# A change to a kernel

A Trainium2 kernel in raw Bass. Each change is traced through the code before it is run; then its result is given, and at the end why.

## The inputs

The reference program's inputs, by name, type and shape:

~~~text
x: float32 [2, 2048, 512]
ctx_2048: float32 [2, 154, 1024]
L0_attn_Wqkv: float32 [512, 1536]
L0_attn_bqkv: float32 [1536]
L0_attn_Wproj: float32 [512, 512]
L0_attn_bproj: float32 [512]
L0_attn_mapping: int32 [2048]
L0_xattn_Wq: float32 [512, 1024]
L0_xattn_Wkv: float32 [1024, 2048]
L0_xattn_null_kv: float32 [2, 64]
L0_xattn_Wout: float32 [1024, 512]
L0_xattn_ln_scale: float32 [512]
L0_xattn_ln_bias: float32 [512]
L0_ffn_Wr: float32 [512, 8]
L0_ffn_br: float32 [8]
L0_ffn_W1: float32 [8, 512, 512]
L0_ffn_b1: float32 [8, 512]
L0_ffn_W2: float32 [8, 512, 512]
L0_ffn_b2: float32 [8, 512]
~~~

## The kernel

This version passes the check below. Parts that the changes do not touch are left out, as marked.

~~~python
import concourse.bass as bass
from concourse import mybir
from concourse.alu_op_type import AluOpType as ALU
from contextlib import ExitStack
F32 = mybir.dt.float32
F32R = mybir.dt.float32r
BF16 = mybir.dt.bfloat16
I32 = mybir.dt.int32
ACT = mybir.ActivationFunctionType
AX = mybir.AxisListType
P = 128
B, M, D = 2, 2048, 512
# ... lines 13 to 16 left out
KD = D // P
# ... lines 18 to 51 left out
def product(pe, out, lhs, rhs, first, last):
    (lh, ll), (rh, rl) = lhs, rhs
    pe.matmul(out, lh, rh, start=first, stop=False)
    pe.matmul(out, lh, rl, start=False, stop=False)
    return pe.matmul(out, ll, rh, start=False, stop=last)
def decoder_kernel(nc, x, ctx, wqkv, bqkv, wproj, bproj, mapping, wq2, wkv2, null_kv, wout, ln_scale, ln_bias,
# ... lines 58 to 66 left out
    with ExitStack() as keep:
        def sb(name, shape, dt=F32, stack=keep):
            return stack.enter_context(nc.sbuf_tensor(name, shape, dt))
# ... lines 70 to 73 left out
        def retire(pool):
            assert pool is nc.gpsimd
# ... lines 76 to 78 left out
        banks = keep.enter_context(nc.psum_tensor("bank", [P, 8, 512], F32))
        bank = [banks[:, n, :] for n in range(8)]
# ... lines 81 to 112 left out
        with nc.Block() as block:
            stage_a = ExitStack()
            with stage_a:
# ... lines 116 to 128 left out
                with ExitStack() as st:
# ... lines 130 to 135 left out
                    tail = self_attention(nc, block, sem, retire, lambda *a: sb(*a, stack=st), late, banks, x_rows, x_tiles, x1_tiles, ident, head_mask,
# ... lines 137 to 140 left out
            with ExitStack() as st:
                tail = cross_attention(nc, block, sem, retire, lambda *a: sb(*a, stack=st), lay, tail, banks, x1_tiles, out_tiles, slots_dram, slot_tiles,
# ... lines 143 to 147 left out
def setup(nc, block, sem, sb, bank, x_rows, ctx, wqkv, bqkv, wproj, bproj, mapping, wkv2, null_kv, ln_scale, ln_bias, wr, br,
# ... lines 149 to 213 left out
    CR = 3 * 2
# ... lines 215 to 390 left out
    def _(dve):
# ... lines 392 to 403 left out
        def turn(r):
            dve.wait_ge(turned_high, r + 1)
            src = bank[TURN_BANKS[r % 4]][:, :].rearrange("p (k t) -> p k t", k=4)
            if r < CR:
                part = slice(4 * (r % 2), 4 * (r % 2) + 4)
                cols = slice((r // 2) * P, (r // 2 + 1) * P) if r < 4 else slice(2 * P, 2 * P + 64)
                high, low = ct_h[:, part, cols], ct_l[:, part, cols]
                src = src if r < 4 else src[:, :, 0:64]
                if r >= 4:
                    dve.tensor_tensor(ct_h[:, part, 2 * P + 64:3 * P], src, high.bitcast(F32), ALU.subtract)
            else:
                part = (slice(None), slice(None), slice(((r - CR) % 4) * P, ((r - CR) % 4 + 1) * P))
                high, low = (a[part] for a in xkt[(r - CR) // 4])
            dve.tensor_tensor(low, src, high.bitcast(F32), ALU.subtract).then_inc(turned_low, 1)
# ... lines 418 to 517 left out
    def _(pe):
# ... lines 519 to 544 left out
        for n in range(NC):
            if n > 0:
                pe.wait_ge(raw_low, n + 1)
            for c in range(HB if n < KB else 3):
                evicted(m)
                for k in range(KC):
# ... lines 551 to 554 left out
                    if n < KB:
                        w = [a[:, n % 2, k, c * P:(c + 1) * P] for a in (wc_h, wc_l)]
                        last = product(pe, bank[2 + m % 3][:, 0:CTX_COLS], w,
                                       [a[:, k, 0:CTX_COLS] for a in (ct_h, ct_l)], k == 0, k == KC - 1)
                    elif c < 2:
                        t = [a[:, k, c * P:(c + 1) * P] for a in (ct_h, ct_l)]
                        last = product(pe, bank[2 + m % 3][:, 0:CB], t,
                                       [a[:, n % 2, k, :] for a in (wc_h, wc_l)], k == 0, k == KC - 1)
                    else:
                        for a in (wc_h, wc_l):
                            last = pe.matmul(bank[2 + m % 3][:, 0:CB], ct_h[:, k, 2 * P:3 * P], a[:, n % 2, k, :],
                                             start=k == 0 and a is wc_h, stop=k == KC - 1 and a is wc_l)
# ... lines 567 to 579 left out
        for c in range(KD):
            evicted(m)
            for k in range(KD):
                w = [a[:, k, c * P:(c + 1) * P] for a in wkv_a[0]]
                last = product(pe, bank[2 + m % 3][:, :], w, [a[:, k, :] for a in (xkt_h, xkt_l)], k == 0,
# ... lines 585 to 589 left out
        for n in range(4):
# ... lines 591 to 593 left out
            for k in range(KD):
                t = [a[:, k, n * P:(n + 1) * P] for a in (xkt_h, xkt_l)]
                last = product(pe, bank[5 + n % 2][:, :], t, [a[:, k, :] for a in wkv_a[1]], k == 0, k == KD - 1)
# ... lines 597 to 603 left out
def self_attention(nc, block, sem, retire, sb, late, banks, x_rows, x_tiles, x1_tiles, ident, head_mask, minus_half, bproj_b, wq_h, wq_l,
                   wp_h, wp_l, bq_col, k1, v1, idx_all, head_pick, head_spread, less, seg_tab, wq2, wout, lay, floor, early, k2, big_h,
                   big_l, tiles, turned_h, turned_l, wide):
    xg, xt_h, xt_l = tiles, turned_h, turned_l
# ... lines 608 to 637 left out
    s_banks, a_banks = banks[:, 0:4, 0:P], banks[:, 0:4, P:2 * P]
    sum_bank, r_bank, o_bank = banks[:, 4, :], banks[:, 4, :], banks[:, 5, :]
    x_bank, q_bank = ([banks[:, 6, :], banks[:, 7, :]] for _ in range(2))
# ... lines 641 to 645 left out
    e_banks = banks[:, 0:2, :]
    v_bank = [banks[:, 5, :], banks[:, 4, :]]
# ... lines 648 to 757 left out
    def _(act):
# ... lines 759 to 768 left out
        def xt_copy(i, k):
            act.wait_ge(s["x_turned"], G * i + k + 1)
            act.activation(xt_h[:, :, k * P:(k + 1) * P], columns(x_bank[k % 2][:, :]), ACT.Copy)\
# ... lines 772 to 825 left out
        def late_keys(c):
            act.wait_ge(late["kv_done"], late["made"] + c + 1)
            act.activation(k1[:, c, NSEG:2 * NSEG, :],
                           banks[:, 2 + (late["made"] + c) % 3, :].rearrange("p (s k) -> p s k", s=NSEG), ACT.Identity,
# ... lines 830 to 860 left out
    def _(dve):
# ... lines 862 to 886 left out
        def xt_copy(i, k):
            dve.wait_ge(s["x_high"], G * i + k + 1)
            dve.tensor_tensor(xt_l[:, :, k * P:(k + 1) * P], columns(x_bank[k % 2][:, :]),
                              xt_h[:, :, k * P:(k + 1) * P].bitcast(F32), ALU.subtract)\
# ... lines 891 to 999 left out
        def late_split(a, high, low):
            dve.wait_ge(late["raw_high"], late["splits"] - 1 + a)
            dve.tensor_tensor(low[:, :, :], late["raw"][:, a, :].rearrange("p (k n) -> p k n", k=KD),
                              high[:, :, :].bitcast(F32), ALU.subtract).then_inc(late["raw_low"], 1)
# ... lines 1004 to 1046 left out
    def _(pe):
# ... lines 1048 to 1054 left out
        def queries(i, c, begin=0, end=KD):
# ... lines 1056 to 1060 left out
            for k in range(begin, end):
                last = product(pe, q_bank[c % 2][:, :],
                               [a[:, k, c * P:(c + 1) * P] for a in ((big_h, big_l) if i == NG else (wq_h, wq_l))],
                               [a[:, k, :] for a in (xt_h, xt_l)], k == 0, k == KD - 1)
# ... lines 1065 to 1107 left out
        def project(n, begin=0, end=KD):
# ... lines 1109 to 1111 left out
            for c in range(begin, end):
                last = product(pe, o_bank[:, :], [a[:, n % 2, c, :] for a in (at_h, at_l)],
# ... lines 1114 to 1169 left out
        def late_keys(c):
            m = late["made"] + c
            pe.wait_ge(late["kv_evac"], m - 2 + late["evicted"] - late["made"] - KD)
            for k in range(KD):
                last = product(pe, banks[:, 2 + m % 3, :], [a[:, k, c * P:(c + 1) * P] for a in late["wkv"][0]],
                               [a[:, k, :] for a in late["xt"]], k == 0, k == KD - 1)
            last.then_inc(late["kv_done"], 1)
        def late_values(n):
# ... lines 1178 to 1180 left out
            for k in range(KD):
                last = product(pe, v_bank[n % 2], [a[:, k, n * P:(n + 1) * P] for a in late["xt"]],
# ... lines 1183 to 1197 left out
        for c in range(1, KD):
            queries(0, c)
        scores(0, 0)
        for i in range(NG):
            first(i, G * i)
            middle(i, 1, G * i + 1)
            middle(i, 2, G * i + 2)
            last(i, G * i + 3)
        first_scores(0)
        project(NT - 1)
        queries(NG, 6)
        first_scores(1)
        queries(NG, 7)
    return dict(normed=s["normed"], x1_made=s["x1_made"], q_evac=s["q_evac"], e_done=s["e_done"], e_max=s["e_max"],
                e_padded=s["e_padded"], e_exp=s["e_exp"], e_recip=s["e_recip"],
                e_scaled=s["e_scaled"], wo_raw=wo_raw, wo_loaded=wo_loaded, wo_high=s["wo_high"], wo_low=s["wo_low"])
def cross_attention(nc, block, sem, retire, sb, lay, late, banks, x1_tiles, out_tiles, slots_dram, slot_tiles, w1, w2, ident, upper,
                    ones, minus_half, rev, token_int, token_f, lns_b, lnb_b, br_b, wr_sb, k2, v2_main, v2_rest, early,
                    wq_h, wq_l, xn, xt_h, xt_l, qt, rows):
    (neg_top, total, recip), prob, wo_h, wo_l = early
    sb("b_prob_place", [P, 2, PS, PAIR])
    pt = sb("b_pt", [P, 4 + H2, P])
    ws = sb("b_ws", [P, D])
    sb("b_wo_place", [P, 2, KI, D])
    flat = prob[:, :, :, :].rearrange("p a j k -> p a (j k)")
    ot_h, ot_l = sb("b_ot_h", [P, KI, P], F32R), sb("b_ot_l", [P, KI, P], F32R)
    yt = sb("b_yt", [P, KD, P])
    kinds = ("x", "w", "y")
    stats = {k: sb(f"b_{k}_stats", [P, 6]) for k in kinds}
    mv = {k: sb(f"b_{k}_mv", [P, 2]) for k in kinds[:2]}
    var_eps = sb("b_var", [P, 3])
    var_eps = {k: var_eps[:, j:j + 1] for j, k in enumerate(kinds)}
    rstd = {k: sb(f"b_{k}_rstd", [P, G if k == "y" else 1]) for k in kinds}
    neg_wr = sb("b_neg_wr", [P, E])
    merge = sb("b_merge", [P, E])
    logit = sb("b_logit", [P, G, E])
    q_e, onehot = sb("b_q_e", [P, G, E]), sb("b_onehot", [P, G, E])
    p_e, r_e = q_e, onehot
    before = sb("b_before", [P, G + 1, E])
    routing = sb("b_routing", [P, 6, G])
    c4 = {k: routing[:, j, :] for j, k in enumerate(("top4", "sum4", "gate4", "rank4", "pos4", "slot4"))}
    counts = sb("b_counts", [P, 2, G, E])
    slot_idx = sb("b_slot_idx", [P, G], I32)
    names = ("padded wr_summed wr_negated wr_padded parted parts_kept x_loaded0 x_loaded1 x_loaded2 x_loaded3 x_normed x_turned "
             "x_high x_low q_done q_evac s_done s_max s_exp s_recip s_scaled pt_turned pt_evac pt_evac_act o_done "
             "ot_high ot_low w_done w_evac w_centred xr_biased x2_made y_turned y_evac l_done l_evac l_ready "
             "route_step route_exp counted counts_read routed scattered expert_high expert_low first_normed "
             "first_turned first_high first_low numbered placed mine_normed mine_high mine_low").split()
    s = {n: sem("b_" + n) for n in names}
    xr_loaded = [sem(f"b_xr_loaded{k}") for k in range(2 * G)]
    x2_stored = [sem(f"b_x2_stored{k}") for k in range(2 * G)]
    first_rows = [sem(f"b_first_rows{k}") for k in range(G)]
    expert_loaded = [sem("b_expert_loaded0"), sem("b_expert_loaded1")]
    ln = {k: {n: sem(f"b_{k}_{n}") for n in ("stats", "aggr", "eps", "rstd")} for k in kinds}
    s_banks, pt_bank, w_bank, q_bank, xy_bank = banks[:, 0:2, :], *(banks[:, k, :] for k in (2, 3, 4, 5))
    ot_bank = (banks[:, 6, :], banks[:, 7, :])
    NB = NG // B
    HERE = {0: 0, 1: 1, 2: 4, 3: 6}
    BATCHES = [(G * g, G) for g in range(NG - 1)] + [(NT - G, G - 1), (NT - 1, 1)]
    LAST = len(BATCHES) - 1
    STEPS = [21 + c for _, c in BATCHES[:LAST - 1]] + [23, 16]
    BASE = [sum(STEPS[:r]) for r in range(len(BATCHES))]
    TOPS, CHOSEN, READY = 2, 6, 14
    SENT = [16 * sum(c for _, c in BATCHES[:r]) for r in range(len(BATCHES) + 1)]
    new_raw = qt[:, 0, :, :].rearrange("p c t -> p (c t)").rearrange("p (a n) -> p a n", a=2)
    new_h, new_l = (a[:, :, :].rearrange("p k n -> p (k n)").rearrange("p (m n) -> p m n", m=2) for a in (wq_h, wq_l))
    half = 4 * KI * G * P
    mine, numbers = lay("b_mine", [P, D], F32, "wide", half), lay("b_numbers", [P, CAP], F32, "wide", half + 8 * D)
    mine_h, mine_l = lay("b_mine_h", [P, D], F32R, "wide", half + 16 * D), lay("b_mine_l", [P, D], F32R, "wide", half + 20 * D)
    numbers_i = lay("b_numbers_i", [P, CAP], I32, "wide", half + 24 * D)
    picked = lay("b_picked", [P, CAP], F32R, "wide", half + 28 * D)
    def run(step):
        for i in range(NG + 1):
            for t in range(G):
                step(i, t, G * i + t)
    def there(i):
        return 0 <= i < NG
    def tiled(n):
        return 0 <= n < NT
    def quartered(n):
        return 0 < n < NT - G - 2
    def deferred(i, t):
        return t == 3 and there(i + 1)
    first_banks = [banks[:, k, :] for k in (1, 4, 6, 7)]
    def wo_part(a, u):
        return a[:, 2 * u:2 * u + 2, :]
    def row(n):
        return rows[:, n // G % 2, n % G, 0:D]
    @block.sync
    def _(sp):
        def load_rows(i):
            need(sp, s["scattered"], SENT[max(i - 1, 0)])
            for m in range(G * i, G * (i + 1)):
                need(sp, x2_stored[m % (2 * G)], 16 * (m // (2 * G)))
                sp.dma_start(row(m), x1_tiles[:, m, :]).then_inc(xr_loaded[m % (2 * G)], 16)
        def step(i, t, n):
            if n == NT - G - 1:
                need(sp, s["s_done"], NS * n)
                for m, w in enumerate((w1, w2)):
                    sp.dma_start(new_raw[:, m, :].rearrange("p (k n) -> p k n", k=KD),
                                 w[0, :, :].rearrange("(k p) n -> p k n", p=P)).then_inc(expert_loaded[m], 16)
            if tiled(n - 2):
                need(sp, s["x2_made"], n - 1)
                sp.dma_start(out_tiles[:, n - 2, :], row(n - 2)).then_inc(x2_stored[(n - 2) % (2 * G)], 16)
            if t == 0 and there(i + 2):
                for k in range(G):
                    need(sp, s["x_turned"], G * i + k + 1)
                    sp.dma_start(xn[:, k, :], x1_tiles[:, G * (i + 2) + k, :]).then_inc(s[f"x_loaded{k}"], 16)
            if t == 3 and there(i + 1):
                load_rows(i + 1)
        load_rows(0)
        run(step)
        sp.wait_ge(s["scattered"], SENT[LAST])
        for k in range(G):
            sp.wait_ge(x2_stored[k], 16 * NT // (2 * G))
            sp.dma_start(rows[:, 0, k, :], slot_tiles[:, k, :]).then_inc(first_rows[k], 16)
        for k in range(G, 2 * G):
            sp.wait_ge(x2_stored[k], 16 * NT // (2 * G))
    @block.gpsimd
    def _(pool):
        def power(kind, count):
            hold(pool, ln[kind]["eps"], count)
            k = (count - 1) % G if kind == "y" else 0
            pool.tensor_tensor(rstd[kind][:, k:k + 1], var_eps[kind][:, :], minus_half[:, 0:1], ALU.pow)\
                .then_inc(ln[kind]["rstd"], 1)
        def add_bias(n):
            hold(pool, xr_loaded[n % (2 * G)], 16 * (n // (2 * G) + 1))
            pool.tensor_tensor(row(n), row(n), lnb_b[:, :], ALU.add).then_inc(s["xr_biased"], 1)
        def scatter(r, begin=0, end=G):
            first, c = BATCHES[r]
            hold(pool, s["routed"], r + 1)
            for m in range(first + begin, first + min(end, c)):
                pool.indirect_dma_start(out=slots_dram, out_offset=bass.IndirectOffsetOnAxis(
                    ap=slot_idx[:, m % G:m % G + 1], axis=0), in_=rows[:, m // G % 2, m % G, :], in_offset=None)\
                    .then_inc(s["scattered"], 16)
        def step(i, t, n):
            if t == 3 and 0 < i < NG - 1:
                scatter(i - 1)
            if t == 1 and there(i + 2):
                power("x", n)
            if n == NT - 1:
                hold(pool, s["s_done"], NS * (NT - 1))
                pool.iota(numbers_i[:, :], pattern=[[1, CAP]], base=-T, channel_multiplier=0)\
                    .then_inc(s["numbered"], 1)
                add_bias(n)
                scatter(i - 1, 0, G - 1)
                power("w", n)
                power("y", n - 1)
                scatter(i - 1, G - 1)
                return
            if n == NT:
                power("y", n - 1)
                scatter(LAST - 1)
                power("w", n)
                return
            if tiled(n - 2):
                power("y", n - 1)
            if n == NT + 1:
                for k in range(G):
                    hold(pool, first_rows[k], 16)
                scatter(LAST)
            if tiled(n):
                add_bias(n)
            if not deferred(i, t) and tiled(n - 1):
                power("w", n)
            if t and there(i + 2):
                power("x", n + 1)
# ... lines 1365 to 1372 left out
    def _(act):
# ... lines 1374 to 1391 left out
        def xt_copy(i, k):
            need(act, s["x_turned"], G * (i - 1) + k + 1)
            act.activation(xt_h[:, :, k * P:(k + 1) * P],
# ... lines 1395 to 1417 left out
        def first_norm(k):
            act.wait_ge(first_rows[k], 16)
            act.activation(xn[:, k, :], rows[:, 0, k, 0:D], ACT.Identity, bias=rows[:, 0, k, D + 2:D + 3],
                           scale=rows[:, 0, k, D + 3:D + 4]).then_inc(s["first_normed"], 1)
# ... lines 1422 to 1473 left out
        def step(i, t, n):
# ... lines 1475 to 1481 left out
            if n == NT:
# ... lines 1483 to 1497 left out
                for k in range(KD):
                    need(act, s["first_turned"], k + 1)
                    act.activation(xt_h[:, k, :], first_banks[k], ACT.Copy).then_inc(s["first_high"], 1)
# ... lines 1501 to 1551 left out
    def _(dve):
# ... lines 1553 to 1582 left out
        def xt_copy(i, k):
            need(dve, s["x_high"], G * (i - 1) + k + 1)
            dve.tensor_tensor(xt_l[:, :, k * P:(k + 1) * P],
                              (q_bank if k % 2 else xy_bank).rearrange("p (k t) -> p k t", k=KD),
                              xt_h[:, :, k * P:(k + 1) * P].bitcast(F32), ALU.subtract)\
# ... lines 1588 to 1778 left out
        def first_rest(k):
            need(dve, s["first_high"], k + 1)
            dve.tensor_tensor(xt_l[:, k, :], first_banks[k], xt_h[:, k, :].bitcast(F32), ALU.subtract)\
                .then_inc(s["first_low"], 1)
# ... lines 1783 to 1826 left out
        def expert_split(k):
            m, cols = k // 4, slice(k % 4 * 512, k % 4 * 512 + 512)
            need(dve, s["expert_high"], k + 1)
            dve.tensor_tensor(new_l[:, m, cols], new_raw[:, m, cols], new_h[:, m, cols].bitcast(F32),
                              ALU.subtract).then_inc(s["expert_low"], 1)
# ... lines 1832 to 1971 left out
    def _(pe):
# ... lines 1973 to 2018 left out
        def queries(i, c, first=0, end=KD):
# ... lines 2020 to 2022 left out
            for k in range(first, end):
                last = product(pe, q_bank, [a[:, k, c * P:(c + 1) * P] for a in (wq_h, wq_l)],
                               [a[:, k, :] for a in (xt_h, xt_l)], k == 0, k == KD - 1)
            if end == KD:
                last.then_inc(s["q_done"], 1)
        def output(n, first, end):
# ... lines 2029 to 2034 left out
            for c in range(first, end):
                w = 2 * (c % 4) + c // 4
                last = product(pe, w_bank, [a[:, c, :] for a in (ot_h, ot_l)],
# ... lines 2038 to 2094 left out
        def turn_first(k):
            need(pe, s["first_normed"], k + 1)
            for c in range(KD):
                last = pe.matmul(first_banks[c][:, k * P:(k + 1) * P], xn[:, k, c * P:(c + 1) * P], ident[:, :],
# ... lines 2099 to 2101 left out
        def pick(part, ready):
            need(pe, s["placed"], 1)
            need(pe, ready, 1)
            for c in range(KD):
                pe.matmul(first_banks[c], part[:, c * P:(c + 1) * P], picked[:, :], start=False, stop=False,
# ... lines 2107 to 2181 left out
                else:
                    output(n - 1, 6, 8)
            if asked and t == 1:
                queries(i + 1, 1 if i else 3)
            if now:
                turn_p(n, 4)
            if shown:
                turn_y(n - 2)
            if asked and t == 3:
                queries(i + 1, 7)
            if asked and t < 3 and (i or t > 1):
                queries(i + 1, (0, 2, 4)[t])
            if quartered(n - 2):
                quarters(n - 2)
            if past and asked and t == 3:
                output(n - 1, 6, 7)
            if ahead:
                scores(n + 1, 2)
            if now:
                values(n)
            if t == 2 and there(i - 1):
                count(i - 1)
            if shown:
                logits(n - 2)
            if past and asked and t == 3:
                output(n - 1, 7, 8)
            if asked and (t == 2 or t == 1 and i):
                queries(i + 1, 2 * t + 1)
        def closing(t, n):
            scores(n + 1, 0)
            turn_p(n, 0)
            output(n - 1, 0, 2)
            turn_p(n, 1)
            output(n - 1, 2, 4)
            turn_p(n, 2)
            scores(n + 1, 1)
            turn_p(n, 3)
            output(n - 1, 4, 6)
            turn_p(n, 4)
            output(n - 1, 6, 8)
            turn_y(n - 2)
            scores(n + 1, 2)
            values(n)
            if t == 2:
                count(NG - 2)
            logits(n - 2)
        def first_scores():
            first, end = BURSTS[NS - 1]
            pe.wait_ge(late["e_exp"], NS - 1)
            pe.wait_ge(late["q_evac"], KD * NG + end)
            for j in range(first, end):
                for h in range(2):
                    rows_h, o = slice(D2 * h, D2 * h + D2), (j - first) * L2
                    last = pe.matmul(s_banks[:, h, o:o + L2], qt[rows_h, 0, j, 0:P], k2[rows_h, 0, j, :], start=True,
                                     stop=True)
            last.then_inc(late["e_done"], 1)
        def opening():
            pe.wait_ge(late["normed"], NT + 2 * G)
            pe.wait_ge(late["x1_made"], NT)
            turn_x(1, 0)
            turn_x(1, 1)
            first_scores()
            for k in range(KD):
                last = pe.matmul(w_bank[:, 0:E], ones[:, :], wr_sb[:, k, 0:E], start=k == 0, stop=k == KD - 1)
            last.then_inc(s["wr_summed"], 1)
            turn_x(1, 2)
            turn_x(1, 3)
            pe.wait_ge(late["e_exp"], NS)
            scores(1, 0)
            pe.wait_ge(late["e_scaled"], NS)
            turn_p(0, 0)
            turn_p(0, 1)
            queries(1, 0)
            turn_p(0, 2)
            scores(1, 1)
            turn_p(0, 3)
            queries(1, 1)
            turn_p(0, 4)
            scores(1, 2)
            values(0)
# ... lines 2262 to 2268 stand in the diff
    w_h, w_l = ([a[:, :, :].rearrange("p k n -> p (k n)").rearrange("p (m k n) -> p m k n", m=2, k=KD),
                 sb(f"c_w_{k}", [P, 2, KD, D], F32R)] for k, a in (("h", big_h), ("l", big_l)))
    b1_col = sb("c_b1", [P, 2, KD])
    b2_b = sb("c_b2", [P, 2, D])
    gate, token = sb("c_gate", [P, 2, G]), sb("c_token", [P, 2, G], I32)
    base = sb("c_base", [P, 2, G, D])
    h = wide[:, 1, G:G + 2, :]
    ht_h, ht_l = sb("c_ht_h", [P, KD, G * P], F32R), sb("c_ht_l", [P, KD, G * P], F32R)
    res = wide[:, 1, 0:G, :]
    names = ("w_loaded0 w_loaded1 w_high w_low b_loaded0 b_loaded1 rows_loaded0 rows_loaded1 "
             "normed scaled based tails x_turned x_high x_low h_done h_relu h_high h_low "
             "o_done res_made scattered0 scattered1 scattered2 scattered3").split()
    s = {n: sem("c_" + n) for n in names}
    h_bank, x_bank, o_bank = bank[0:2], bank[2:4], bank[4:6]
    def run(eng, prepare, work):
        def pair(p, last):
            for k in range(2):
                work(2 * p + k, k, not (last and k))
        prepare(0, 0)
        pair(0, False)
        with eng.Fori(1, E // 2 - 1) as p:
            pair(p, False)
        pair(E // 2 - 1, True)
    def times(e, par):
        return (e - par) // 2 if isinstance(e, int) else (e - par) >> 1
    def opens(e):
        return isinstance(e, int) and e == 0
    def rows_there(eng, e, par):
        hold(eng, s[f"rows_loaded{par}"], 16 * (times(e, par) + par))
    @block.sync
    def _(sp):
        def load(e, par):
            if isinstance(e, int) and e == 1:
                sp.dma_start(rows[:, par, :, :], slot_tiles[:, G:2 * G, :]).then_inc(s[f"rows_loaded{par}"], 16)
                sp.wait_ge(late["expert_low"], 8)
                for m, w in enumerate((w1, w2)):
                    sp.dma_start(raw[:, m, :].rearrange("p (k n) -> p k n", k=KD),
                                 w[1, :, :].rearrange("(k p) n -> p k n", p=P)).then_inc(s[f"w_loaded{m}"], 16)
            elif not opens(e):
                need(sp, s["based"], G * (e - 1))
                need(sp, s["normed"], G * (e - 2))
                need(sp, s["tails"], e - 1)
                sp.dma_start(rows[:, par, :, :], slot_tiles[:, bass.ds(G * e, G), :])\
                    .then_inc(s[f"rows_loaded{par}"], 16)
                for m, w in enumerate((w1, w2)):
                    need(sp, s["w_low"], 2 * (e - 2) + m + 1)
                    sp.dma_start(raw[:, m, :].rearrange("p (k n) -> p k n", k=KD),
                                 w[bass.ds(e, 1), :, :].rearrange("a (k p) n -> p (a k) n", p=P))\
                        .then_inc(s[f"w_loaded{m}"], 16)
            need(sp, s["h_relu"], KD * (e - 1))
            need(sp, s["scaled"], G * (e - 1))
            with nc.allow_non_contiguous_dma(reason="a bias by column"):
                sp.dma_start(b1_col[:, par, :], b1[bass.ds(e, 1), :].rearrange("a (c p) -> p (a c)", p=P))\
                    .then_inc(s[f"b_loaded{par}"], 16)
            sp.dma_start(b2_b[:, par, :], b2[bass.ds(e, 1), :].to_broadcast([P, D]))\
                .then_inc(s[f"b_loaded{par}"], 16)
        def first_load(e, par):
            sp.wait_ge(late["w_done"], late["outputs"])
            load(e, par)
            sp.wait_ge(late["scattered"], late["sent"])
            sp.wait_ge(late["first_normed"], G)
            for k in range(G):
                sp.dma_start(rows[:, 0, k, :], slot_tiles[:, k, :]).then_inc(late["first_rows"][k], 16)
        def work(e, par, more):
            if more:
                load(e + 1, 1 - par)
        run(sp, first_load, work)
    @block.gpsimd
    def _(pool):
        def prepare(e, par):
            for k in range(G):
                hold(pool, s["scaled"], G * e + k + 1)
                pool.tensor_tensor(base[:, par, k, :], base[:, par, k, :], rows[:, par, k, 0:D], ALU.add)\
                    .then_inc(s["based"], 1)
        def work(e, par, more):
            if more:
                prepare(e + 1, 1 - par)
            else:
                pool.drain()
            for k in range(G):
# ... lines 2349 to 2357 left out
    def _(act):
        def weights(e, par, m):
            need(act, s[f"w_loaded{m}"], 16 * e)
            act.activation(w_h[par][:, m, :, :], raw[:, m, :].rearrange("p (k n) -> p k n", k=KD), ACT.Copy)\
# ... lines 2362 to 2373 left out
        def xt_copy(e, k):
            need(act, s["x_turned"], G * (e - 1) + k + 1)
            act.activation(xt_h[:, :, k * P:(k + 1) * P],
# ... lines 2377 to 2380 left out
        def work(e, par, more):
            hold(act, s[f"b_loaded{par}"], 32 * (times(e, par) + 1))
            for c in range(KD):
                need(act, s["h_done"], KD * e + c + 1)
                need(act, s["h_low"], KD * e + c - 1)
                act.activation(h[:, c % 2, :], h_bank[c % 2][:, :], ACT.Relu, bias=b1_col[:, par, c:c + 1])\
# ... lines 2387 to 2398 left out
                xt_copy(e + 1, 3)
                scale_bias(e + 1, 1 - par)
                weights(e + 1, 1 - par, 1)
            elif more:
                scale_bias(e + 1, 1 - par)
                for k in range(G):
                    xt_copy(e + 1, k)
                weights(e + 1, 1 - par, 1)
        run(act, prepare, work)
    @block.vector
    def _(dve):
        def norm(e, par):
            need(dve, s["x_turned"], G * (e - 1))
            rows_there(dve, e, par)
            for k in range(G):
                dve.tensor_scalar(y[:, k, :], rows[:, par, k, 0:D], rows[:, par, k, D + 3:D + 4],
                                  rows[:, par, k, D + 2:D + 3], ALU.mult, ALU.add).then_inc(s["normed"], 1)
        def weights(e, par, m):
            need(dve, s["w_high"], 2 * (e - 1) + m + 1)
            dve.tensor_tensor(w_l[par][:, m, :, :], raw[:, m, :].rearrange("p (k n) -> p k n", k=KD),
                              w_h[par][:, m, :, :].bitcast(F32), ALU.subtract).then_inc(s["w_low"], 1)
        def tail(e, par):
            for k in range(G):
                hold(dve, s[f"scattered{k}"], 16 * (e - 1))
            dve.tensor_copy(gate[:, par, :], rows[:, par, :, D])
            dve.tensor_scalar(token[:, par, :], rows[:, par, :, D + 1].bitcast(I32), 0, None, ALU.add)\
                .then_inc(s["tails"], 1)
        def xt_copy(e, k):
            need(dve, s["x_high"], G * (e - 1) + k + 1)
            dve.tensor_tensor(xt_l[:, :, k * P:(k + 1) * P],
                              x_bank[k % 2][:, :].rearrange("p (k t) -> p k t", k=KD),
                              xt_h[:, :, k * P:(k + 1) * P].bitcast(F32), ALU.subtract)\
                .then_inc(s["x_low"], 1)
        def prepare(e, par):
            pass
        def h_low(e, c):
            need(dve, s["h_high"], KD * e + c + 1)
            dve.tensor_tensor(ht_l[:, c, :], h[:, c % 2, :], ht_h[:, c, :].bitcast(F32), ALU.subtract)\
                .then_inc(s["h_low"], 1)
        def finish(e, par, k):
            need(dve, s["o_done"], G * e + k + 1)
            need(dve, s["based"], G * e + k + 1)
            need(dve, s["tails"], e + 1)
            need(dve, s[f"scattered{k}"], 16 * e)
            dve.scalar_tensor_tensor(res[:, k, :], o_bank[k % 2][:, :], gate[:, par, k:k + 1],
                                     base[:, par, k, :], ALU.mult, ALU.add).then_inc(s["res_made"], 1)
        def work(e, par, more):
            h_low(e, 0)
            h_low(e, 1)
            if more:
                norm(e + 1, 1 - par)
            h_low(e, 2)
            if opens(e):
                for k in range(G):
                    dve.wait_ge(late["first_rows"][k], 32)
                tail(e, par)
            h_low(e, 3)
            if more and not opens(e):
                weights(e + 1, 1 - par, 0)
            for k in range(G):
                finish(e, par, k)
                if more:
                    for n in ((0, 1), (2,), (3,), ())[k]:
                        xt_copy(e + 1, n)
                if k == 1 and opens(e):
                    weights(e + 1, 1 - par, 0)
            if more:
                tail(e + 1, 1 - par)
                weights(e + 1, 1 - par, 1)
        run(dve, prepare, work)
    @block.tensor
    def _(pe):
        def turn(e, k):
            need(pe, s["normed"], G * (e - 1) + k + 1)
            need(pe, s["x_low"], G * (e - 1) + k - 1)
            for c in range(KD):
                last = pe.transpose(x_bank[k % 2][:, c * P:(c + 1) * P], y[:, k, c * P:(c + 1) * P], ident[:, :])
            last.then_inc(s["x_turned"], 1)
        def prepare(e, par):
            pass
# ... lines 2479 to 2490 stand in the diff
                need(pe, s["h_relu"], KD * e + c - 1)
                for k in range(KD):
                    last = product(pe, h_bank[c % 2][:, :],
                                   [a[par][:, 0, k, c * P:(c + 1) * P] for a in (w_h, w_l)],
                                   [a[:, k, :] for a in (xt_h, xt_l)], k == 0, k == KD - 1)
                last.then_inc(s["h_done"], 1)
            need(pe, s["w_low"], 2 * (e - 1) + 2)
            if opens(e):
                pe.wait_ge(late["expert_low"], 8)
            for k in range(G):
                need(pe, s["res_made"], G * e + k - 1)
                for c in range(KD):
                    if k == 0:
                        need(pe, s["h_low"], KD * e + c + 1)
                    last = product(pe, o_bank[k % 2][:, :], [a[:, c, k * P:(k + 1) * P] for a in (ht_h, ht_l)],
                                   [a[par][:, 1, c, :] for a in (w_h, w_l)], c == 0, c == KD - 1)
                last.then_inc(s["o_done"], 1)
                if more:
                    for n in ((0, 1), (2,), (3,), ())[k]:
                        turn(e + 1, n)
        run(pe, prepare, work)
_INS = ['x', 'ctx_2048', 'L0_attn_Wqkv', 'L0_attn_bqkv', 'L0_attn_Wproj', 'L0_attn_bproj', 'L0_attn_mapping',
        'L0_xattn_Wq', 'L0_xattn_Wkv', 'L0_xattn_null_kv', 'L0_xattn_Wout', 'L0_xattn_ln_scale', 'L0_xattn_ln_bias',
        'L0_ffn_Wr', 'L0_ffn_br', 'L0_ffn_W1', 'L0_ffn_b1', 'L0_ffn_W2', 'L0_ffn_b2']
def kernel(**inputs):
    import numpy as _np
    import concourse.bacc as _bacc
    from concourse import mybir as _mybir
    from concourse.bass_utils import run_bass_kernel_spmd as _run
    nc = _bacc.Bacc("TRN2", target_bir_lowering=False, num_devices=1)
    arrays, args = {}, []
    for name in _INS:
        a = _np.ascontiguousarray(inputs[name])
        arrays[f"in_{name}_dram"] = a
        args.append(nc.dram_tensor(f"in_{name}_dram", a.shape, _mybir.dt.from_np(a.dtype), kind="ExternalInput").ap())
    args.append(nc.dram_tensor("out_0_dram", (B, M, D), F32, kind="ExternalOutput").ap())
    decoder_kernel(nc, *args)
    r = _run(nc, [arrays], core_ids=[0])
    return r.results[0]["out_0_dram"]
~~~

## The check

Each version is built for the chip and then run in the instruction-level simulator with its race detector on. The run must end, and the outputs must be finite and agree with the reference within bounds. A version can fail by a data race, a semaphore race, a deadlock, NaN or inf, wrong values, a read of memory that it has not written, or a refusal by the build. The simulator fills memory that was never written with NaN and refuses most reads of bytes that still belong to an earlier tile.

## Change 1, to the kernel above

~~~diff
--- before.py
+++ after.py
@@ -2262,7 +2262,8 @@
             queries(1, 2)
         run(step)
     return dict(w_done=s["w_done"], outputs=NT, scattered=s["scattered"], sent=SENT[LAST + 1], first_rows=first_rows,
-                first_normed=s["first_normed"], first_low=s["first_low"], expert_low=s["expert_low"])
+                first_normed=s["first_normed"],
+                first_high=s["first_high"], first_low=s["first_low"], expert_low=s["expert_low"])
 def experts(nc, block, sem, sb, late, bank, slot_tiles, out_rows, w1, b1, w2, b2, ident, big_h, big_l, y, xt_h,
             xt_l, wide, rows):
     raw = wide[:, 0, :, :].rearrange("p c t -> p (c t)").rearrange("p (a n) -> p a n", a=2)
@@ -2479,12 +2480,22 @@
         def work(e, par, more):
             if opens(e):
                 pe.wait_ge(late["expert_low"], 4)
-                for c, k in ((0, 0), (1, 0), (0, 1), (1, 1), (0, 2), (0, 3), (1, 2), (1, 3)):
-                    pe.wait_ge(late["first_low"], k + 1)
-                    last = product(pe, h_bank[c][:, :], [a[par][:, 0, k, c * P:(c + 1) * P] for a in (w_h, w_l)],
-                                   [a[:, k, :] for a in (xt_h, xt_l)], k == 0, k == KD - 1)
-                    if k == KD - 1:
-                        last.then_inc(s["h_done"], 1)
+                def high(c, k):
+                    for a in (w_h, w_l):
+                        pe.matmul(h_bank[c][:, :], a[par][:, 0, k, c * P:(c + 1) * P], xt_h[:, k, :],
+                                  start=k == 0 and a is w_h, stop=False)
+                def low(c, k):
+                    return pe.matmul(h_bank[c][:, :], w_h[par][:, 0, k, c * P:(c + 1) * P], xt_l[:, k, :],
+                                     start=False, stop=k == KD - 1)
+                for k in range(KD):
+                    pe.wait_ge(late["first_high"], k + 1)
+                    high(0, k)
+                    high(1, k)
+                for c in range(2):
+                    for k in range(KD):
+                        pe.wait_ge(late["first_low"], k + 1)
+                        last = low(c, k)
+                    last.then_inc(s["h_done"], 1)
             need(pe, s["w_low"], 2 * (e - 1) + 1)
             need(pe, s["x_low"], G * e)
             for c in range(2 if opens(e) else 0, KD):
~~~

### Trace

1. The diff has two hunks.
- Hunk 1 adds the key `first_high=s["first_high"]` to the dict returned by `cross_attention`. No new semaphore is made.
- Hunk 2 rewrites the `opens(e)` block in the PE `work` of `experts`. It touches `h_bank[0]` and `h_bank[1]` (banks 0 and 1), `xt_h`, `xt_l`, `w_h[par]`, `w_l[par]`, and semaphores `first_high`, `first_low`, `expert_low` and `h_done`. The eight `product` calls, each behind `first_low`, become 16 high matmuls behind `first_high`, then 8 low matmuls behind `first_low`.

2. Hunk 1: does the name exist? The list `names` in `cross_attention` holds "first_turned first_high first_low", so `s["first_high"]` is a real semaphore. The increment is `act.activation(xt_h[:, k, :], first_banks[k], ACT.Copy).then_inc(s["first_high"], 1)` for k = 0..3, so its printed total is 4. `experts` already reads `late["first_low"]` from the same dict, so `late["first_high"]` resolves too.

3. Arithmetic of the new block. `product` computes lh·rh, lh·rl, ll·rh. Here lh = `w_h`, ll = `w_l`, rh = `xt_h`, rl = `xt_l`. `high(c, k)` issues w_h·xt_h and w_l·xt_h; `low(c, k)` issues w_h·xt_l. Over k = 0..3 that is 12 matmuls per bank, 24 in all, the same terms as the 8 products of 3. Only the order of the sum changes. Operands have the same shapes and F32R types as before, namely [P, 128] stationary and [P, 512] moving, with one 2 KiB bank as output.

4. Flags. For c = 0, k = 0, `start=k == 0 and a is w_h` is True on w_h. Inside the generator-free loop `a` is the list element itself.
- `w_h` is the Python list of tensors, and `for a in (w_h, w_l)` compares list identity, so it is True once.
- For k = 1, 2, 3 start is False. Bank 1 gets its own start at `high(1, 0)`.
- The two groups are in different banks, and the Trainium skill's PSUM page says `first_mm` clears only the output's 2 KiB bank. Neither group clears the other's bits.
- The stop comes on `low(c, 3)`. The accumulation holds.

5. `h_done`. `low` returns the matmul and `last` after k = 3 is the closing one. The c = 0 loop gives `h_done` = 1, the c = 1 loop gives 2. ACT waits `KD * 0 + c + 1`, that is 1 then 2, which agrees. The remaining c = 2, 3 come from the unchanged loop `range(2 if opens(e) else 0, KD)`. Before c = 2 PE waits `h_relu` ≥ 1; bank 0 has been evacuated then. No count changes.

6. Waits and a cycle. PE waits `first_high` 1, 2, 3, 4, then `first_low` 1..4 for c = 0, and again for c = 1, where they are already met. ACT's `first_high` k needs `first_turned` k+1. `first_rest(k)` on DVE needs `first_high` k+1. `turn_first` and `pick` are PE work of `cross_attention`, ahead of this block. None of the printed waits of those ACT and DVE instructions needs something from the new matmuls, so no deadlock shows.

7. Operand readiness. `high(c, k)` reads `xt_h[:, k, :]`, written by the ACT copy whose completion raises `first_high` to k+1. With one engine incrementing in its FIFO order, value k+1 covers slice k. `low` reads `xt_l[:, k, :]`, written by `first_rest(k)`, which raises `first_low` to k+1. Weights: `w_l` for m = 0 at k = 0..3 is `new_l[:, 0, ...]` from `expert_split(0..3)`, since m = k // 4 and 512 columns each, so `expert_low` ≥ 4 covers it. The high half is written before, since each split needs `expert_high`. RAW is closed for all inputs.

8. Now the outputs. Does someone still use banks 0 and 1 when the first high matmuls write them? `h_bank = bank[0:2]`, with `bank = [banks[:, n, :] for n in range(8)]`. The turned rows of the first expert lie in `first_banks = [banks[:, k, :] for k in (1, 4, 6, 7)]`. So `first_banks[0]` is bank 1, which is also `h_bank[1]`. Bank 0 is not among the four.

9. Readers of bank 1. Two instructions read it.
- ACT: `act.activation(xt_h[:, 0, :], first_banks[0], ACT.Copy)`, which raises `first_high` to 1.
- DVE: `dve.tensor_tensor(xt_l[:, 0, :], first_banks[0], xt_h[:, 0, :].bitcast(F32), ALU.subtract)`, which waits for `first_high` ≥ 1 and on completion raises `first_low` to 1.
In the old block the first write of bank 1 was item (1, 0), behind `pe.wait_ge(late["first_low"], 1)`. That wait protected the operand `xt_l` and also released bank 1 from DVE.

10. The new first trip, k = 0. PE waits `first_high` ≥ 1, issues two matmuls to bank 0, then `high(1, 0)`, whose first matmul has start=True and overwrites all 512 columns of bank 1. At `first_high` = 1 DVE is only permitted to begin reading bank 1. `first_low` is not waited on until the k = 0..3 high loop has been issued. Both instructions cover all 128 partitions, so bank and all four quadrants coincide.

11. Can another path order them? The only other new-block wait is `expert_low` ≥ 4. It would order them only if `first_rest(0)` stood before one of `expert_split(0..3)` in the DVE stream. The DVE `step` that places these calls is left out. What is printed: the W1 load into `new_raw` is issued at n = NT - G - 1, five steps before n == NT, where ACT makes the first-expert copies. The split depends only on `expert_high`, and the old block waited for `expert_low` 4 once, before the per-k `first_low` waits, which fits splits finished earlier. No printed line puts a first-four split behind `first_rest(0)`. Earlier PE waits in `pick` (`placed` and its `ready`) concern producers of the picked rows; they precede the finished turn and cannot cover a DVE read after it.

12. Would it also be an error in hardware terms? The Trainium skill's PSUM page says a TensorE write and a VectorE read on one bank × quadrant together raise `PSUM_COLLISION`, and readers get wrong data. Even without overlap in time, a matmul finishing first would replace turned x by partial hidden sums, and `xt_l[:, 0, :]` would be wrong.

13. The other banks. For k = 1, 2, 3 the sources are banks 4, 6, 7, which `h_bank` never touches; `high(0, k)` and `high(1, k)` there add nothing new. Bank 0 was part of `s_banks`; its last readers are left out, but the printed order gives the bank 0 write no data-free shortcut beyond `first_high` ≥ 1, which comes after the picked rows. `low(1, k)` writes bank 1 after `first_low` ≥ 1, which is safe; the only bad accesses are `high(1, 0)` and, until a `first_low` wait, the later `high(1, k)`.

14. Weighing. Names, flags, sums, counts and input reads close. One fault stands: `high(1, 0)` overwrites bank 1 while `first_rest(0)` may still read it, since the removed `first_low` wait was the release. Wrong values could follow, but the unordered pair in PSUM is met first by the race detector. The remaining doubt is the unprinted DVE order of step 11. The forecast is a data race on bank 1 between PE and DVE.

Verdict before the run: it fails with a data race (chance of passing: 9 in 100).

### Result

The version failed with a data race.

~~~text
PsumBankConflict: PSUM bank conflict (core 0): PE WRITE(bank) and the earlier DVE READ(bank) both use PSUM bank 1, partitions 0-31, and nothing orders them: the earlier instruction is DVE instruction #1726 and engine PE is only synchronized with DVE instructions through #1723.
Prior Instruction I-14272 : DVE TensorTensor wait:S[b_first_high]>=1 out=[dt.float32r@turned_l_set:[[2048, 128], [1, 512]]] in=[dt.float32@bank_set+512:[[4096, 128], [1, 512]], dt.float32@turned_h_set:[[2048, 128], [1, 512]]] op=AluOpType.subtract  update:S[b_first_low]++1
Current Instruction I-20154 :  PE Matmult out=[dt.float32@bank_set+512:[[4096, 128], [1, 512]]] in=[dt.float32r@turned_h_set:[[2048, 128], [1, 512]], dt.float32r@big_h_set+128:[[4096, 128], [1, 128]]] start_tensor_calc=True stop_tensor_calc=False tile_size=(128, 128) tile_position=(0, 0) 
~~~

## Trying a fix

Step 10 found it. I-20154 is `high(1, 0)` on bank 1 (`big_h_set+128`); I-14272, DVE #1726, is `first_rest(0)`. PE is synchronized only through #1723. The repair supplies `first_low` ≥ 1 before that write; waiting after `high(0, 0)` leaves bank 0 early.

~~~diff
--- before.py
+++ after.py
@@ -2491,4 +2491,6 @@
                     pe.wait_ge(late["first_high"], k + 1)
                     high(0, k)
+                    if k == 0:
+                        pe.wait_ge(late["first_low"], 1)
                     high(1, k)
                 for c in range(2):
~~~

`first_low` reaches 1 when `first_rest(0)` completes, so its read of bank 1 precedes `high(1, 0)` and every later write there. That DVE instruction needs only `first_high` ≥ 1, so the wait closes no cycle, and no increment changes. Banks 4, 6 and 7 are not written. The remaining risk is a left-out reader of bank 0, but the run reported no conflict for `high(0, 0)`, which PE issues before I-20154. Chance of passing: 94 in 100.

The patched version passed the check.

The pass confirms that waiting for `first_low` ≥ 1 before `high(1, 0)` closes the race; the patched version was not run on a chip. It gives up only the overlap of `high(1, 0)`, and the high matmuls queued behind it, with `first_rest(0)`. "Banks 4, 6 and 7 are not written" holds for the `opens(e)` block alone: `o_bank = bank[4:6]` later writes bank 4, after `first_low` ≥ 4.

## Why change 1 failed

The rule comes from the message and from the Trainium skill's PSUM page: a TensorE write and a VectorE read of one bank and quadrant need an order between them. Before the change `pe.wait_ge(late["first_low"], k + 1)` stood before product (1, 0) and guarded the bank as well as the operand `xt_l`. A chip could be harmed: by that page an overlap raises `PSUM_COLLISION` and spoils the read, and a matmul landing first would replace the source; not run.

The trace in hindsight. Steps 9 and 10 decided it: one `first_high` value releases both DVE's read and PE's overwrite of bank 1. Step 11 left the DVE order open because the `step` lines are left out; the message settles it, since PE had seen DVE only through #1723.

The list of bad accesses in step 13 stands: ACT's read of bank 1 is closed by `first_high` >= 1, and only DVE's read is left open. Step 13 rested on left-out lines for the last readers of bank 0; the message does not speak of them, and the patched version, which still writes bank 0 behind `first_high` >= 1, passed.

To carry over. When a wait on a low-half semaphore is moved later so that high-half matmuls run first, check whether that wait also released the PSUM bank those matmuls overwrite, by comparing the physical bank numbers behind both names.
